# A change to a kernel

A Trainium2 kernel in Tile for eight cores. Each change is traced through the code before it is run; then its result is given, and at the end why.

## The reference

~~~python
import numpy as np
import jax
import jax.numpy as jnp
def _softmax(x, axis=-1):
    return jax.nn.softmax(x, axis=axis)
def _gelu(x):
    return jax.nn.gelu(x, approximate=True)
def _silu(x):
    return jax.nn.silu(x)
def _sigmoid(x):
    return jax.nn.sigmoid(x)
def _layernorm(x, axis=-1, eps=1e-05):
    m = jnp.mean(x, axis=axis, keepdims=True)
    v = jnp.var(x, axis=axis, keepdims=True)
    return (x - m) / jnp.sqrt(v + eps)
def _scatter_add(tgt, idx, src, axis=0):
    return tgt.at[idx].add(src)
def _segment_sum(src, seg, n):
    return jax.ops.segment_sum(src, seg, n)
kernel_name = 'mk_macaron_d1_jaxref_r4_12f82f'
def setup_float32(seed: int=0):
    np.random.seed(seed)
    _w = jnp.asarray
    def _L0_attn_setup():
        import jax, jax.numpy as jnp
        import numpy as np
        import math
        B, T, E, H = (4, 512, 256, 16)
        D = E // H
        rng = jax.random.key(0)
        k1, k2, k3, k4, k5 = jax.random.split(rng, 5)
        scale_w = 1.0 / math.sqrt(E)
        return {'query': jax.random.normal(k1, (B, T, E), jnp.float32), 'key': jax.random.normal(k2, (B, T, E), jnp.float32), 'value': jax.random.normal(k3, (B, T, E), jnp.float32), 'in_proj_weight': jax.random.normal(k4, (3 * E, E), jnp.float32) * scale_w, 'out_proj_weight': jax.random.normal(k5, (E, E), jnp.float32) * scale_w}
    _L0_attn_in = _L0_attn_setup()
    def _L0_ffn_setup():
        import jax, jax.numpy as jnp
        import numpy as np
        E = 8
        K = 2
        D = 256
        B, N = (4, 1024)
        DC = 128
        key = jax.random.key(0)
        ks = jax.random.split(key, 6)
        x = jax.random.normal(ks[0], (B, N, D), jnp.float32)
        cond = jax.random.normal(ks[1], (B, N, DC), jnp.float32)
        mask = jnp.ones((B, N), jnp.float32)
        W_shared = jax.random.normal(ks[2], (D, D), jnp.float32) * 0.02
        W_expert = jax.random.normal(ks[3], (D, D), jnp.float32) * 0.02
        W_gate = jax.random.normal(ks[4], (D, E - 1), jnp.float32) * 0.02
        bias = jnp.zeros((D,), jnp.float32)
        return dict(x=x, cond=cond, mask=mask, W_shared=W_shared, W_expert=W_expert, W_gate=W_gate, bias=bias)
    _L0_ffn_in = _L0_ffn_setup()
    _d = {'L0_attn_query': _L0_attn_in['query'], 'L0_attn_key': _L0_attn_in['key'], 'L0_attn_value': _L0_attn_in['value'], 'L0_attn_in_proj_weight': _L0_attn_in['in_proj_weight'], 'L0_attn_out_proj_weight': _L0_attn_in['out_proj_weight'], 'L0_ffn_cond': _L0_ffn_in['cond'], 'L0_ffn_mask': _L0_ffn_in['mask'], 'L0_ffn_W_shared': _L0_ffn_in['W_shared'], 'L0_ffn_W_expert': _L0_ffn_in['W_expert'], 'L0_ffn_W_gate': _L0_ffn_in['W_gate'], 'L0_ffn_bias': _L0_ffn_in['bias']}
    _x0 = _d['L0_attn_query']
    _d['L0_attn_query'] = jax.random.normal(jax.random.fold_in(jax.random.key(0), 1), (8, 1024, 256), dtype=_x0.dtype)
    del _x0
    return _d
def reference_float32(L0_attn_query, L0_attn_key, L0_attn_value, L0_attn_in_proj_weight, L0_attn_out_proj_weight, L0_ffn_cond, L0_ffn_mask, L0_ffn_W_shared, L0_ffn_W_expert, L0_ffn_W_gate, L0_ffn_bias):
    def _L0_attn_ref(query, key, value, in_proj_weight, out_proj_weight):
        import jax, jax.numpy as jnp
        import numpy as np
        import math
        B, T, E, H = (4, 512, 256, 16)
        D = E // H
        b, t, e = query.shape
        qkv = jnp.einsum('bte,fe->btf', query, in_proj_weight).reshape(b, t, 3, H, D)
        q = jnp.transpose(qkv[:, :, 0], (0, 2, 1, 3))
        k = jnp.transpose(qkv[:, :, 1], (0, 2, 1, 3))
        v = jnp.transpose(qkv[:, :, 2], (0, 2, 1, 3))
        q = q / math.sqrt(D)
        scores = jnp.einsum('bhqd,bhkd->bhqk', q, k)
        pos = jnp.arange(t)
        causal = pos[:, None] >= pos[None, :]
        scores = jnp.where(causal[None, None], scores, jnp.float32(-jnp.inf))
        attn = jax.nn.softmax(scores, axis=-1)
        out = jnp.einsum('bhqk,bhkd->bhqd', attn, v)
        out = jnp.transpose(out, (0, 2, 1, 3)).reshape(b, t, e)
        out = jnp.einsum('bte,fe->btf', out, out_proj_weight)
        return out
    def _L0_ffn_ref(x, cond, mask, W_shared, W_expert, W_gate, bias):
        import jax, jax.numpy as jnp
        import numpy as np
        E = 8
        K = 2
        D = 256
        B, N = (4, 1024)
        DC = 128
        b, n, d = x.shape
        T = b * n
        xf = x.reshape(T, d)
        scores = jax.nn.softmax(xf @ W_gate, axis=-1)
        expert_weights, _ = jax.lax.top_k(scores, K)
        expert_weights = expert_weights / expert_weights.sum(-1, keepdims=True)
        expert_indices = (jnp.arange(T * K) % E).reshape(T, K)
        te = expert_indices.reshape(-1)
        w = expert_weights.reshape(-1)
        capacity = K * T // E
        order = jnp.argsort(te, stable=True)
        sorted_e = te[order]
        hist = jnp.bincount(te, length=E)
        starts = jnp.concatenate([jnp.zeros((1,), hist.dtype), jnp.cumsum(hist)[:-1]])
        pos = jnp.arange(T * K) - starts[sorted_e]
        valid = pos < capacity
        dest = jnp.where(valid, sorted_e * capacity + pos, E * capacity)
        tok = order // K
        gathered = jnp.zeros((E * capacity + 1, d), x.dtype).at[dest].set(xf[tok])
        gathered = gathered[:-1]
        y = gathered @ W_expert.T
        contrib = w[order][:, None] * y[jnp.minimum(dest, E * capacity - 1)]
        moe_out = jnp.zeros((T, d), x.dtype).at[tok].add(jnp.where(valid[:, None], contrib, 0.0))
        shared = xf @ W_shared.T
        out = (shared + moe_out + bias).reshape(b, n, d)
        return out
    x = L0_attn_query
    x = x + 0.5 * _L0_ffn_ref(_layernorm(x, axis=-1), L0_ffn_cond, L0_ffn_mask, L0_ffn_W_shared, L0_ffn_W_expert, L0_ffn_W_gate, L0_ffn_bias)
    x = x + _L0_attn_ref(_layernorm(x, axis=-1), L0_attn_key, L0_attn_value, L0_attn_in_proj_weight, L0_attn_out_proj_weight)
    x = x + 0.5 * _L0_ffn_ref(_layernorm(x, axis=-1), L0_ffn_cond, L0_ffn_mask, L0_ffn_W_shared, L0_ffn_W_expert, L0_ffn_W_gate, L0_ffn_bias)
    return x
_drawn_inputs = setup_float32
def setup_float32(seed=0):
    import zlib
    import numpy as np
    out = dict(_drawn_inputs(seed))
    spreads = {'L0_ffn_bias': (0.0, 0.1)}
    factors = {}
    for name, (base, spread) in spreads.items():
        noise = np.random.default_rng([zlib.crc32(name.encode()), seed]).standard_normal(out[name].shape)
        drawn = base * np.exp(spread * noise) if base else spread * noise
        out[name] = jnp.asarray(drawn.astype(out[name].dtype))
    for name, factor in factors.items():
        out[name] = (out[name] * factor).astype(out[name].dtype)
    return out
def setup_inputs():
    return {k: jnp.asarray(v).astype(jnp.bfloat16) for k, v in setup_float32(0).items()}
def reference(**inputs):
    out = reference_float32(**{k: v.astype(jnp.float32) for k, v in inputs.items()})
    return jax.tree.map(lambda v: v.astype(jnp.bfloat16), out)
~~~

## The kernel

This version passes the check below.

~~~python
from concourse import mybir
import concourse.bass as bass
F32 = mybir.dt.float32
BF = mybir.dt.bfloat16
I32 = mybir.dt.int32
U16 = mybir.dt.uint16
ALU = mybir.AluOpType
ACTF = mybir.ActivationFunctionType
AX = mybir.AxisListType
LIMIT = 64.0
EPS = 1e-5
NT = 8
H = 16
VW = 17
def input_shard_spec():
    return {"L0_attn_query": (("core_a", "core_b", "hbm"), None, None)}
def kernel(tc, ins, outs):
    nc = tc.nc
    x_in = ins["L0_attn_query"]
    out = outs[0]
    with (
        tc.sbuf_pool(name="const", bufs=1) as cp,
        tc.sbuf_pool(name="work", bufs=3) as wp,
        tc.sbuf_pool(name="probs", bufs=4) as pp,
        tc.psum_pool(name="ps_s", bufs=2) as ps_s,
        tc.psum_pool(name="ps_o", bufs=2) as ps_o,
        tc.psum_pool(name="ps_m", bufs=2) as ps_m,
    ):
        x_sb = cp.tile([128, NT, 256], BF, name="x_sb")
        xv = x_in[0].rearrange("(t p) e -> p t e", p=128)
        wse = cp.tile([128, 2, 2, 256], BF, name="wse")
        win = cp.tile([128, 6, 256], BF, name="win")
        wout = cp.tile([128, 2, 256], BF, name="wout")
        nc.sync.dma_start(out=x_sb[:, 0:1, :], in_=xv[:, 0:1, :])
        nc.scalar.dma_start(out=wse[:, 0], in_=ins["L0_ffn_W_shared"].rearrange("(c p) e -> p c e", p=128))
        nc.sync.dma_start(out=wse[:, 1], in_=ins["L0_ffn_W_expert"].rearrange("(c p) e -> p c e", p=128))
        nc.scalar.dma_start(out=win[:], in_=ins["L0_attn_in_proj_weight"].rearrange("(c p) e -> p c e", p=128))
        nc.sync.dma_start(out=x_sb[:, 1:4, :], in_=xv[:, 1:4, :])
        nc.sync.dma_start(out=x_sb[:, 4:8, :], in_=xv[:, 4:8, :])
        nc.scalar.dma_start(out=wout[:], in_=ins["L0_attn_out_proj_weight"].rearrange("(c p) e -> p c e", p=128))
        brow = cp.tile([128, 256], BF, name="brow")
        nc.vector.memset(brow[:], 0.0)
        nc.sync.dma_start(out=brow[0:1, :], in_=ins["L0_ffn_bias"].rearrange("(o e) -> o e", o=1))
        ident = cp.tile([128, 128], BF, name="ident")
        nc.gpsimd.memset(ident[:], 1.0)
        nc.gpsimd.affine_select(out=ident[:], in_=ident[:], pattern=[[-1, 128]], compare_op=ALU.is_equal,
                                fill=0.0, base=0, channel_multiplier=1)
        halfrow = cp.tile([128, 128], BF, name="halfrow")
        nc.gpsimd.memset(halfrow[:], 0.0)
        nc.gpsimd.memset(halfrow[0:1, :], 0.5)
        zeros = cp.tile([128, H * VW], BF, name="zeros")
        nc.gpsimd.memset(zeros[:], 0.0)
        nhalf = cp.tile([128, 1], F32, name="nhalf")
        nc.gpsimd.memset(nhalf[:], -0.5)
        onescol = cp.tile([128, 1], F32, name="onescol")
        nc.gpsimd.memset(onescol[:], 1.0)
        gind = cp.tile([128, 4], F32, name="gind")
        nc.gpsimd.memset(gind[:], 0.0)
        kaux = cp.tile([128, 1], F32, name="kaux")
        nc.gpsimd.memset(kaux[:], 0.0)
        for g in range(4):
            nc.gpsimd.memset(gind[32 * g:32 * g + 32, g:g + 1], 1.0)
            nc.gpsimd.memset(kaux[32 * g:32 * g + 1, :], 1.0)
        qkT = cp.tile([128, 8, NT * 128], BF, name="qkT")
        v_sb = cp.tile([128, NT, H, VW], BF, name="v_sb")
        nc.gpsimd.memset(v_sb[:, :, :, 16:17], 1.0)
        mabs = cp.tile([128, 8, 128], BF, name="mabs")
        nc.vector.memset(mabs[:], 0.0)
        wcT = cp.tile([128, 2, 256], BF, name="wcT")
        wqkT = cp.tile([128, 2, 1024], BF, name="wqkT")
        nc.vector.memset(wqkT[:], 0.0)
        wvT = cp.tile([128, 2, 256], BF, name="wvT")
        woT = cp.tile([128, 2, 256], BF, name="woT")
        pw = ps_m.tile([128, 2, 256], F32, name="pw", tag="m")
        for ec in range(2):
            for fc in range(2):
                for s in range(2):
                    nc.tensor.matmul(pw[:, ec, fc * 128:(fc + 1) * 128], lhsT=wse[:, s, fc, ec * 128:(ec + 1) * 128],
                                     rhs=ident[:], start=(s == 0), stop=(s == 1), skip_group_check=True)
        nc.vector.tensor_scalar(out=wcT[:], in0=pw[:], scalar1=0.5, scalar2=None, op0=ALU.mult)
        def transpose_w(src, fc0):
            p = ps_m.tile([128, 2, 256], BF, name="pwt", tag="m")
            for ec in range(2):
                for fc in range(2):
                    nc.tensor.transpose(p[:, ec, fc * 128:(fc + 1) * 128], src[:, fc0 + fc, ec * 128:(ec + 1) * 128], ident[:])
            return p
        def load_qk_weights():
            for which, scale in ((0, 0.25), (1, 1.0)):
                p = transpose_w(win, 2 * which)
                for ec in range(2):
                    dst = wqkT[:, ec, which * 512:(which + 1) * 512].rearrange("p (h r) -> p h r", r=32)[:, :, 1:17]
                    src = p[:, ec, :].rearrange("p (h d) -> p h d", d=16)
                    nc.vector.tensor_scalar(out=dst, in0=src, scalar1=scale, scalar2=None, op0=ALU.mult)
            p = transpose_w(win, 4)
            nc.scalar.copy(wvT[:], p[:])
        def load_o_weights():
            p = transpose_w(wout, 0)
            nc.vector.tensor_copy(woT[:], p[:])
        def layernorm(src, name):
            st = wp.tile([128, 6], F32, name="st" + name)
            mv = wp.tile([128, 2], F32, name="mv" + name)
            rs = wp.tile([128, 1], F32, name="rs" + name)
            nc.vector.bn_stats(out=st[:], in_=src)
            nc.vector.bn_aggr(out=mv[:], in_=st[:])
            nc.vector.tensor_scalar(out=rs[:], in0=mv[:, 1:2], scalar1=EPS, scalar2=None, op0=ALU.add)
            nc.gpsimd.tensor_tensor(out=rs[:], in0=rs[:], in1=nhalf[:], op=ALU.pow)
            xn = wp.tile([128, 256], BF, name="xn" + name)
            nc.vector.tensor_scalar(out=xn[:], in0=src, scalar1=mv[:, 0:1], scalar2=rs[:], op0=ALU.subtract, op1=ALU.mult)
            return xn
        def transposed(xn, name, eng="v"):
            p = ps_m.tile([128, 2, 128], BF, name="pt" + name, tag="m")
            for ec in range(2):
                nc.tensor.transpose(p[:, ec, :], xn[:, ec * 128:(ec + 1) * 128], ident[:])
            xt = wp.tile([128, 2, 128], BF, name="xt" + name)
            if eng == "s":
                nc.scalar.copy(xt[:], p[:])
            else:
                nc.vector.tensor_copy(xt[:], p[:])
            return xt
        def ffn(src, dst, name, eng="v"):
            xt = transposed(layernorm(src, name), name, eng)
            p = ps_m.tile([128, 256], F32, name="pf" + name, tag="m")
            nc.tensor.matmul(p[:], lhsT=halfrow[:], rhs=brow[:], start=True, stop=False)
            for ec in range(2):
                nc.tensor.matmul(p[:], lhsT=xt[:, ec, :], rhs=wcT[:, ec, :], start=False, stop=(ec == 1))
            nc.vector.tensor_tensor(out=dst, in0=p[:], in1=src, op=ALU.add)
        x1 = [cp.tile([128, 256], F32, name=f"x1_{t}") for t in range(NT)]
        on = [cp.tile([128, 256], BF, name=f"on_{t}") for t in range(NT)]
        def prologue(t):
            eng = "s" if t < 2 else "v"
            ffn(x_sb[:, t, :], x1[t][:], "a", eng)
            if t == 0:
                load_qk_weights()
            xt = transposed(layernorm(x1[t][:], "b"), "b", eng)
            sl = slice(t * 128, (t + 1) * 128)
            for half in range(2):
                p = ps_m.tile([128, 4, 128], F32, name="pqk", tag="m")
                for c in range(4):
                    for ec in range(2):
                        nc.tensor.matmul(p[:, c, :], lhsT=wqkT[:, ec, (half * 4 + c) * 128:(half * 4 + c + 1) * 128],
                                         rhs=xt[:, ec, :], start=(ec == 0), stop=(ec == 1), skip_group_check=True)
                if half == 0:
                    nc.vector.tensor_copy(qkT[:, 0:4, sl], p[:])
                else:
                    nc.vector.tensor_scalar(out=qkT[:, 4:8, sl], in0=p[:], scalar1=kaux[:], scalar2=None, op0=ALU.add)
            pv = ps_m.tile([128, 256], F32, name="pv", tag="m")
            for ec in range(2):
                nc.tensor.matmul(pv[:], lhsT=xt[:, ec, :], rhs=wvT[:, ec, :], start=(ec == 0), stop=(ec == 1))
            nc.vector.tensor_copy(v_sb[:, t, :, 0:16], pv[:].rearrange("p (h d) -> p h d", d=16))
            ab = wp.tile([128, 8, 128], BF, name="ab")
            nc.vector.tensor_scalar(out=ab[:].bitcast(U16), in0=qkT[:, :, sl].bitcast(U16), scalar1=0x7FFF, scalar2=None,
                                    op0=ALU.bitwise_and)
            nc.vector.tensor_tensor(out=mabs[:], in0=mabs[:], in1=ab[:], op=ALU.max)
        def attention(i):
            o = ps_o.tile([128, H, VW], F32, name="o")
            nc.tensor.matmul(o[:].rearrange("p h d -> p (h d)"), lhsT=ident[:], rhs=zeros[:], start=True, stop=False,
                             skip_group_check=True)
            blocks = [(p, j) for p in range(8) for j in range(i + 1)]
            q0 = i * 128
            for c0 in range(0, len(blocks), 4):
                four = blocks[c0:c0 + 4]
                s = ps_s.tile([128, 2, 512], F32, name="s")
                for n, (p, j) in enumerate(four):
                    c = p % 4
                    for r in range(2):
                        g = (p // 4) * 2 + r
                        nc.tensor.matmul(s[:, r, n * 128:(n + 1) * 128],
                                         lhsT=qkT[32 * g:32 * g + 32, 4 + c, j * 128:(j + 1) * 128],
                                         rhs=qkT[32 * g:32 * g + 32, c, q0:q0 + 128], start=True, stop=True,
                                         skip_group_check=True)
                pt = pp.tile([128, 2, 512], BF, name="pt")
                nc.scalar.activation(out=pt[:], in_=s[:], func=ACTF.Exp)
                for n, (p, j) in enumerate(four):
                    if j == i:
                        blk = pt[:, :, n * 128:(n + 1) * 128]
                        nc.gpsimd.affine_select(out=blk, in_=blk, pattern=[[0, 2], [1, 128]], compare_op=ALU.is_ge,
                                                fill=0.0, base=0, channel_multiplier=-1)
                for n, (p, j) in enumerate(four):
                    for r in range(2):
                        h = (p % 4) * 4 + (p // 4) * 2 + r
                        nc.tensor.matmul(o[:, h, :], lhsT=pt[:, r, n * 128:(n + 1) * 128], rhs=v_sb[:, j, h, :],
                                         start=False, stop=(c0 + n == len(blocks) - 1 and r == 1), skip_group_check=True)
            rl = wp.tile([128, H, 1], F32, name="rl")
            nc.vector.reciprocal(rl[:], o[:, :, 16:17])
            nc.vector.tensor_tensor(out=on[i][:].rearrange("p (h d) -> p h d", d=16), in0=o[:, :, 0:16],
                                    in1=rl[:].to_broadcast([128, H, 16]), op=ALU.mult)
        every = [cp.tile([128, 8, 256], BF, name=f"every{t}") for t in range(NT)]
        mine = [cp.tile([128, 256], BF, name=f"mine{t}") for t in range(NT)]
        def post(i):
            xt = transposed(on[i], "c")
            p = ps_m.tile([128, 256], F32, name="py", tag="m")
            for ec in range(2):
                nc.tensor.matmul(p[:], lhsT=xt[:, ec, :], rhs=woT[:, ec, :], start=(ec == 0), stop=(ec == 1))
            x2 = wp.tile([128, 256], F32, name="x2")
            nc.vector.tensor_tensor(out=x2[:], in0=p[:], in1=x1[i][:], op=ALU.add)
            ffn(x2[:], mine[i][:], "d")
        def check_and_shift():
            mx = wp.tile([128, 8], F32, name="mx")
            nc.vector.tensor_reduce(out=mx[:], in_=mabs[:], axis=AX.X, op=ALU.max)
            pr = wp.tile([128, 4], F32, name="pr")
            nc.vector.tensor_tensor(out=pr[:], in0=mx[:, 0:4], in1=mx[:, 4:8], op=ALU.mult)
            pg = wp.tile([128, 4, 4], F32, name="pg")
            nc.vector.tensor_tensor(out=pg[:], in0=pr[:].rearrange("p (c o) -> p c o", o=1).to_broadcast([128, 4, 4]),
                                    in1=gind[:].rearrange("p (o g) -> p o g", o=1).to_broadcast([128, 4, 4]), op=ALU.mult)
            pb = ps_m.tile([1, 16], F32, name="pb", tag="m")
            nc.tensor.matmul(pb[:], lhsT=onescol[:], rhs=pg[:].rearrange("p c g -> p (c g)"), start=True, stop=True)
            bnd = wp.tile([1, 1], F32, name="bnd")
            nc.vector.tensor_reduce(out=bnd[:], in_=pb[:], axis=AX.X, op=ALU.max)
            safe = wp.tile([1, 1], I32, name="safe")
            nc.vector.tensor_scalar(out=safe[:], in0=bnd[:], scalar1=LIMIT, scalar2=None, op0=ALU.is_le)
            flag = nc.values_load(safe[0:1, 0:1], min_val=0, max_val=1)
            with tc.If(flag == 0):
                for i in range(NT):
                    true_max(i)
        def true_max(i):
            q0 = i * 128
            w = (i + 1) * 128
            neg = wp.tile([128, 4, 128], BF, name="neg")
            nc.vector.memset(neg[:], 0.0)
            for h in range(H):
                c, g = divmod(h, 4)
                s = ps_s.tile([128, 2, 512], F32, name="s")
                sf = s[:].rearrange("p a b -> p (a b)")
                for k0 in range(0, w, 512):
                    k1 = min(w, k0 + 512)
                    nc.tensor.matmul(sf[:, k0:k1], lhsT=qkT[32 * g:32 * g + 32, c, q0:q0 + 128],
                                     rhs=qkT[32 * g:32 * g + 32, 4 + c, k0:k1], start=True, stop=True, skip_group_check=True)
                sm = wp.tile([128, 1024], F32, name="sm")
                nc.vector.tensor_copy(sm[:, 0:w], sf[:, 0:w])
                nc.gpsimd.affine_select(out=sm[:, q0:w], in_=sm[:, q0:w], pattern=[[-1, 128]], compare_op=ALU.is_ge,
                                        fill=-3.0e38, base=0, channel_multiplier=1)
                m1 = wp.tile([128, 1], F32, name="m1")
                nc.vector.tensor_reduce(out=m1[:], in_=sm[:, 0:w], axis=AX.X, op=ALU.max)
                nc.vector.tensor_scalar(out=neg[:, c, 32 * g:32 * g + 1], in0=m1[:], scalar1=-1.0, scalar2=None, op0=ALU.mult)
            p = ps_m.tile([128, 4, 128], BF, name="pn", tag="m")
            for c in range(4):
                nc.tensor.transpose(p[:, c, :], neg[:, c, :], ident[:])
            nc.vector.tensor_tensor(out=qkT[:, 0:4, q0:q0 + 128], in0=p[:], in1=qkT[:, 0:4, q0:q0 + 128], op=ALU.add)
        for t in range(NT):
            prologue(t)
        load_o_weights()
        check_and_shift()
        for i in range(NT):
            attention(i)
            post(i)
            with tc.collective(replica_groups=[list(range(8))], shared_outs=[every[i][:]], sems=1) as cc:
                (recv,) = cc.sems
                cc.remote_dma_broadcast_einops(every[i][:], mine[i][:], remote_sem=recv, repeat="R p f -> S p R f")
                cc.wait_inc(recv, 16, acquire=[every[i][:]])
            nc.sync.dma_start(out=out[:, i * 128:(i + 1) * 128, :].rearrange("r p f -> p r f"), in_=every[i][:])
~~~

## The check

Each version is built for the chip and then run in the instruction-level simulator with its race detector on. The run must end, and the outputs must be finite and agree with the reference within bounds. A version can fail by a data race, a semaphore race, a deadlock, NaN or inf, wrong values, a read of memory that it has not written, or a refusal by the build. The simulator fills memory that was never written with NaN and refuses most reads of bytes that still belong to an earlier tile. Tile gives a tile its slot at its first write; tiles of one tag take their slots in the order in which the code first writes them, while other ready work may be reordered; a deadlock over slots is found when the kernel is built.

## Change 1, to the kernel above

~~~diff
--- before.py
+++ after.py
@@ -12,6 +12,8 @@
 NT = 8
 H = 16
 VW = 17
+LEAD = 2
+CHECK_AFTER = 3
 def input_shard_spec():
     return {"L0_attn_query": (("core_a", "core_b", "hbm"), None, None)}
 def kernel(tc, ins, outs):
@@ -31,72 +33,81 @@
         wse = cp.tile([128, 2, 2, 256], BF, name="wse")
         win = cp.tile([128, 6, 256], BF, name="win")
         wout = cp.tile([128, 2, 256], BF, name="wout")
+        hb = cp.tile([128, 256], BF, name="hb")
+        nc.sync.dma_start(out=wse[:, 0], in_=ins["L0_ffn_W_shared"].rearrange("(c p) e -> p c e", p=128))
+        nc.scalar.dma_start(out=wse[:, 1], in_=ins["L0_ffn_W_expert"].rearrange("(c p) e -> p c e", p=128))
         nc.sync.dma_start(out=x_sb[:, 0:1, :], in_=xv[:, 0:1, :])
-        nc.scalar.dma_start(out=wse[:, 0], in_=ins["L0_ffn_W_shared"].rearrange("(c p) e -> p c e", p=128))
-        nc.sync.dma_start(out=wse[:, 1], in_=ins["L0_ffn_W_expert"].rearrange("(c p) e -> p c e", p=128))
-        nc.scalar.dma_start(out=win[:], in_=ins["L0_attn_in_proj_weight"].rearrange("(c p) e -> p c e", p=128))
-        nc.sync.dma_start(out=x_sb[:, 1:4, :], in_=xv[:, 1:4, :])
+        nc.scalar.dma_start(out=win[:, 0:4], in_=ins["L0_attn_in_proj_weight"][0:512, :].rearrange("(c p) e -> p c e", p=128))
+        nc.sync.dma_start(out=hb[:], in_=ins["L0_ffn_bias"].rearrange("(o e) -> o e", o=1).to_broadcast([128, 256]))
+        nc.sync.dma_start(out=x_sb[:, 1:2, :], in_=xv[:, 1:2, :])
+        nc.scalar.dma_start(out=win[:, 4:6], in_=ins["L0_attn_in_proj_weight"][512:768, :].rearrange("(c p) e -> p c e", p=128))
+        nc.sync.dma_start(out=x_sb[:, 2:4, :], in_=xv[:, 2:4, :])
         nc.sync.dma_start(out=x_sb[:, 4:8, :], in_=xv[:, 4:8, :])
-        nc.scalar.dma_start(out=wout[:], in_=ins["L0_attn_out_proj_weight"].rearrange("(c p) e -> p c e", p=128))
-        brow = cp.tile([128, 256], BF, name="brow")
-        nc.vector.memset(brow[:], 0.0)
-        nc.sync.dma_start(out=brow[0:1, :], in_=ins["L0_ffn_bias"].rearrange("(o e) -> o e", o=1))
+        nc.sync.dma_start(out=wout[:], in_=ins["L0_attn_out_proj_weight"].rearrange("(c p) e -> p c e", p=128))
         ident = cp.tile([128, 128], BF, name="ident")
         nc.gpsimd.memset(ident[:], 1.0)
         nc.gpsimd.affine_select(out=ident[:], in_=ident[:], pattern=[[-1, 128]], compare_op=ALU.is_equal,
                                 fill=0.0, base=0, channel_multiplier=1)
-        halfrow = cp.tile([128, 128], BF, name="halfrow")
-        nc.gpsimd.memset(halfrow[:], 0.0)
-        nc.gpsimd.memset(halfrow[0:1, :], 0.5)
+        nhalf = cp.tile([128, 1], F32, name="nhalf")
+        nc.gpsimd.memset(nhalf[:], -0.5)
+        hmask = cp.tile([128, 8, 128], BF, name="hmask")
+        nc.gpsimd.memset(hmask[:], 1.0)
+        nc.gpsimd.affine_select(out=hmask[:], in_=hmask[:], pattern=[[-16, 8], [0, 128]], compare_op=ALU.is_ge,
+                                fill=0.0, base=0, channel_multiplier=1)
+        nc.gpsimd.affine_select(out=hmask[:], in_=hmask[:], pattern=[[16, 8], [0, 128]], compare_op=ALU.is_ge,
+                                fill=0.0, base=15, channel_multiplier=-1)
         zeros = cp.tile([128, H * VW], BF, name="zeros")
         nc.gpsimd.memset(zeros[:], 0.0)
-        nhalf = cp.tile([128, 1], F32, name="nhalf")
-        nc.gpsimd.memset(nhalf[:], -0.5)
-        onescol = cp.tile([128, 1], F32, name="onescol")
-        nc.gpsimd.memset(onescol[:], 1.0)
-        gind = cp.tile([128, 4], F32, name="gind")
-        nc.gpsimd.memset(gind[:], 0.0)
-        kaux = cp.tile([128, 1], F32, name="kaux")
-        nc.gpsimd.memset(kaux[:], 0.0)
-        for g in range(4):
-            nc.gpsimd.memset(gind[32 * g:32 * g + 32, g:g + 1], 1.0)
-            nc.gpsimd.memset(kaux[32 * g:32 * g + 1, :], 1.0)
-        qkT = cp.tile([128, 8, NT * 128], BF, name="qkT")
+        ones = cp.tile([128, 128], F32, name="ones")
+        nc.gpsimd.memset(ones[:], 1.0)
+        NQ = NT
+        qm = [cp.tile([128, 2, 8, 128], BF, name=f"qm{n}") for n in range(NQ)]
+        for n in range(2, NQ):
+            nc.gpsimd.memset(qm[n][:].bitcast(mybir.dt.uint32), 0)
+        qkT = cp.tile([128, 4, NT * 128], BF, name="qkT")
         v_sb = cp.tile([128, NT, H, VW], BF, name="v_sb")
         nc.gpsimd.memset(v_sb[:, :, :, 16:17], 1.0)
-        mabs = cp.tile([128, 8, 128], BF, name="mabs")
-        nc.vector.memset(mabs[:], 0.0)
+        mabs = cp.tile([128, 4, 128], BF, name="mabs")
+        hmaskf = cp.tile([128, 8], F32, name="hmaskf")
+        nc.gpsimd.tensor_copy(hmaskf[:], hmask[:, :, 0])
+        hb2 = cp.tile([128, 256], BF, name="hb2")
+        nc.gpsimd.tensor_scalar(out=hb2[:], in0=hb[:], scalar1=0.5, scalar2=None, op0=ALU.mult)
         wcT = cp.tile([128, 2, 256], BF, name="wcT")
-        wqkT = cp.tile([128, 2, 1024], BF, name="wqkT")
-        nc.vector.memset(wqkT[:], 0.0)
+        wqkT = cp.tile([128, 2, 512], BF, name="wqkT")
         wvT = cp.tile([128, 2, 256], BF, name="wvT")
         woT = cp.tile([128, 2, 256], BF, name="woT")
-        pw = ps_m.tile([128, 2, 256], F32, name="pw", tag="m")
-        for ec in range(2):
-            for fc in range(2):
-                for s in range(2):
-                    nc.tensor.matmul(pw[:, ec, fc * 128:(fc + 1) * 128], lhsT=wse[:, s, fc, ec * 128:(ec + 1) * 128],
-                                     rhs=ident[:], start=(s == 0), stop=(s == 1), skip_group_check=True)
-        nc.vector.tensor_scalar(out=wcT[:], in0=pw[:], scalar1=0.5, scalar2=None, op0=ALU.mult)
+        wsum = cp.tile([128, 2, 256], F32, name="wsum")
+        wcen = cp.tile([128, 2, 256], BF, name="wcen")
+        wmean = cp.tile([128, 2], F32, name="wmean")
+        nc.vector.tensor_tensor(out=wsum[:], in0=wse[:, 0], in1=wse[:, 1], op=ALU.add)
+        nc.vector.tensor_reduce(out=wmean[:], in_=wsum[:], axis=AX.X, op=ALU.add)
+        nc.vector.tensor_scalar(out=wmean[:], in0=wmean[:], scalar1=1.0 / 256, scalar2=None, op0=ALU.mult)
+        for fc in range(2):
+            nc.vector.tensor_scalar(out=wcen[:, fc], in0=wsum[:, fc], scalar1=wmean[:, fc:fc + 1], scalar2=0.5,
+                                    op0=ALU.subtract, op1=ALU.mult)
         def transpose_w(src, fc0):
             p = ps_m.tile([128, 2, 256], BF, name="pwt", tag="m")
             for ec in range(2):
                 for fc in range(2):
                     nc.tensor.transpose(p[:, ec, fc * 128:(fc + 1) * 128], src[:, fc0 + fc, ec * 128:(ec + 1) * 128], ident[:])
             return p
-        def load_qk_weights():
-            for which, scale in ((0, 0.25), (1, 1.0)):
-                p = transpose_w(win, 2 * which)
-                for ec in range(2):
-                    dst = wqkT[:, ec, which * 512:(which + 1) * 512].rearrange("p (h r) -> p h r", r=32)[:, :, 1:17]
-                    src = p[:, ec, :].rearrange("p (h d) -> p h d", d=16)
-                    nc.vector.tensor_scalar(out=dst, in0=src, scalar1=scale, scalar2=None, op0=ALU.mult)
+        nc.scalar.copy(wcT[:], transpose_w(wcen, 0)[:])
+        def load_qkv_weights():
+            p = transpose_w(win, 0)
+            nc.scalar.mul(wqkT[:, :, 0:256], p[:], 0.25)
+            p = transpose_w(win, 2)
+            nc.scalar.copy(wqkT[:, :, 256:512], p[:])
             p = transpose_w(win, 4)
             nc.scalar.copy(wvT[:], p[:])
         def load_o_weights():
             p = transpose_w(wout, 0)
             nc.vector.tensor_copy(woT[:], p[:])
-        def layernorm(src, name):
+        def evac(out_ap, in_ap, eng):
+            if eng == "s":
+                nc.scalar.copy(out_ap, in_ap)
+            else:
+                nc.vector.tensor_copy(out_ap, in_ap)
+        def stats(src, name):
             st = wp.tile([128, 6], F32, name="st" + name)
             mv = wp.tile([128, 2], F32, name="mv" + name)
             rs = wp.tile([128, 1], F32, name="rs" + name)
@@ -104,147 +115,174 @@
             nc.vector.bn_aggr(out=mv[:], in_=st[:])
             nc.vector.tensor_scalar(out=rs[:], in0=mv[:, 1:2], scalar1=EPS, scalar2=None, op0=ALU.add)
             nc.gpsimd.tensor_tensor(out=rs[:], in0=rs[:], in1=nhalf[:], op=ALU.pow)
-            xn = wp.tile([128, 256], BF, name="xn" + name)
-            nc.vector.tensor_scalar(out=xn[:], in0=src, scalar1=mv[:, 0:1], scalar2=rs[:], op0=ALU.subtract, op1=ALU.mult)
-            return xn
-        def transposed(xn, name, eng="v"):
+            return mv, rs
+        def transposed(src, name, eng):
             p = ps_m.tile([128, 2, 128], BF, name="pt" + name, tag="m")
             for ec in range(2):
-                nc.tensor.transpose(p[:, ec, :], xn[:, ec * 128:(ec + 1) * 128], ident[:])
+                nc.tensor.transpose(p[:, ec, :], src[:, ec * 128:(ec + 1) * 128], ident[:])
             xt = wp.tile([128, 2, 128], BF, name="xt" + name)
-            if eng == "s":
-                nc.scalar.copy(xt[:], p[:])
-            else:
-                nc.vector.tensor_copy(xt[:], p[:])
+            evac(xt[:], p[:], eng)
             return xt
-        def ffn(src, dst, name, eng="v"):
-            xt = transposed(layernorm(src, name), name, eng)
+        def ffn(src, dst, name, eng):
+            _, rs = stats(src, name)
+            xt = transposed(src, name, eng)
+            xb = wp.tile([128, 256], F32, name="xb" + name)
+            nc.gpsimd.tensor_tensor(out=xb[:], in0=src, in1=hb2[:], op=ALU.add)
             p = ps_m.tile([128, 256], F32, name="pf" + name, tag="m")
-            nc.tensor.matmul(p[:], lhsT=halfrow[:], rhs=brow[:], start=True, stop=False)
-            for ec in range(2):
-                nc.tensor.matmul(p[:], lhsT=xt[:, ec, :], rhs=wcT[:, ec, :], start=False, stop=(ec == 1))
-            nc.vector.tensor_tensor(out=dst, in0=p[:], in1=src, op=ALU.add)
-        x1 = [cp.tile([128, 256], F32, name=f"x1_{t}") for t in range(NT)]
+            for ec in range(2):
+                nc.tensor.matmul(p[:], lhsT=xt[:, ec, :], rhs=wcT[:, ec, :], start=(ec == 0), stop=(ec == 1))
+            nc.vector.scalar_tensor_tensor(out=dst, in0=p[:], scalar=rs[:], in1=xb[:], op0=ALU.mult, op1=ALU.add)
+        x1 = [cp.tile([128, 256], BF, name=f"x1_{t}") for t in range(NT)]
         on = [cp.tile([128, 256], BF, name=f"on_{t}") for t in range(NT)]
         def prologue(t):
             eng = "s" if t < 2 else "v"
             ffn(x_sb[:, t, :], x1[t][:], "a", eng)
             if t == 0:
-                load_qk_weights()
-            xt = transposed(layernorm(x1[t][:], "b"), "b", eng)
+                load_qkv_weights()
+            mv, rs = stats(x1[t][:], "b")
+            xn = wp.tile([128, 256], BF, name="xn")
+            nc.vector.tensor_scalar(out=xn[:], in0=x1[t][:], scalar1=mv[:, 0:1], scalar2=rs[:], op0=ALU.subtract, op1=ALU.mult)
+            xt = transposed(xn, "b", eng)
             sl = slice(t * 128, (t + 1) * 128)
-            for half in range(2):
-                p = ps_m.tile([128, 4, 128], F32, name="pqk", tag="m")
-                for c in range(4):
-                    for ec in range(2):
-                        nc.tensor.matmul(p[:, c, :], lhsT=wqkT[:, ec, (half * 4 + c) * 128:(half * 4 + c + 1) * 128],
-                                         rhs=xt[:, ec, :], start=(ec == 0), stop=(ec == 1), skip_group_check=True)
-                if half == 0:
-                    nc.vector.tensor_copy(qkT[:, 0:4, sl], p[:])
-                else:
-                    nc.vector.tensor_scalar(out=qkT[:, 4:8, sl], in0=p[:], scalar1=kaux[:], scalar2=None, op0=ALU.add)
+            p = ps_m.tile([128, 4, 128], F32, name="pqk", tag="m")
+            for c in range(4):
+                for ec in range(2):
+                    nc.tensor.matmul(p[:, c, :], lhsT=wqkT[:, ec, c * 128:(c + 1) * 128],
+                                     rhs=xt[:, ec, :], start=(ec == 0), stop=(ec == 1), skip_group_check=True)
+            nc.vector.tensor_copy(qkT[:, 0:2, sl], p[:, 0:2, :])
+            evac(qkT[:, 2:4, sl], p[:, 2:4, :], eng)
+            q = qm[t % NQ]
+            if t < 2:
+                for c in range(2):
+                    nc.vector.tensor_tensor(out=q[:, c], in0=qkT[:, c:c + 1, sl].to_broadcast([128, 8, 128]), in1=hmask[:], op=ALU.mult)
+            else:
+                for s in range(8):
+                    nc.sync.dma_start(out=q[16 * s:16 * s + 16, :, s, :], in_=qkT[16 * s:16 * s + 16, 0:2, sl])
             pv = ps_m.tile([128, 256], F32, name="pv", tag="m")
             for ec in range(2):
                 nc.tensor.matmul(pv[:], lhsT=xt[:, ec, :], rhs=wvT[:, ec, :], start=(ec == 0), stop=(ec == 1))
-            nc.vector.tensor_copy(v_sb[:, t, :, 0:16], pv[:].rearrange("p (h d) -> p h d", d=16))
-            ab = wp.tile([128, 8, 128], BF, name="ab")
-            nc.vector.tensor_scalar(out=ab[:].bitcast(U16), in0=qkT[:, :, sl].bitcast(U16), scalar1=0x7FFF, scalar2=None,
-                                    op0=ALU.bitwise_and)
-            nc.vector.tensor_tensor(out=mabs[:], in0=mabs[:], in1=ab[:], op=ALU.max)
+            evac(v_sb[:, t, :, 0:16], pv[:].rearrange("p (h d) -> p h d", d=16), eng)
+            if t == 0:
+                nc.vector.tensor_scalar(out=mabs[:].bitcast(U16), in0=qkT[:, :, sl].bitcast(U16), scalar1=0x7FFF, scalar2=None,
+                                        op0=ALU.bitwise_and)
+            else:
+                ab = wp.tile([128, 4, 128], BF, name="ab")
+                nc.vector.tensor_scalar(out=ab[:].bitcast(U16), in0=qkT[:, :, sl].bitcast(U16), scalar1=0x7FFF, scalar2=None,
+                                        op0=ALU.bitwise_and)
+                nc.vector.tensor_tensor(out=mabs[:], in0=mabs[:], in1=ab[:], op=ALU.max)
+        safe = cp.tile([128, 1], I32, name="safe")
+        def normalise(o, dst):
+            rl = wp.tile([128, H, 1], F32, name="rl")
+            nc.vector.reciprocal(rl[:], o[:, :, 16:17])
+            nc.vector.tensor_tensor(out=dst.rearrange("p (h d) -> p h d", d=16), in0=o[:, :, 0:16],
+                                    in1=rl[:].to_broadcast([128, H, 16]), op=ALU.mult)
         def attention(i):
             o = ps_o.tile([128, H, VW], F32, name="o")
             nc.tensor.matmul(o[:].rearrange("p h d -> p (h d)"), lhsT=ident[:], rhs=zeros[:], start=True, stop=False,
                              skip_group_check=True)
-            blocks = [(p, j) for p in range(8) for j in range(i + 1)]
-            q0 = i * 128
-            for c0 in range(0, len(blocks), 4):
-                four = blocks[c0:c0 + 4]
-                s = ps_s.tile([128, 2, 512], F32, name="s")
-                for n, (p, j) in enumerate(four):
-                    c = p % 4
-                    for r in range(2):
-                        g = (p // 4) * 2 + r
-                        nc.tensor.matmul(s[:, r, n * 128:(n + 1) * 128],
-                                         lhsT=qkT[32 * g:32 * g + 32, 4 + c, j * 128:(j + 1) * 128],
-                                         rhs=qkT[32 * g:32 * g + 32, c, q0:q0 + 128], start=True, stop=True,
-                                         skip_group_check=True)
-                pt = pp.tile([128, 2, 512], BF, name="pt")
-                nc.scalar.activation(out=pt[:], in_=s[:], func=ACTF.Exp)
-                for n, (p, j) in enumerate(four):
+            q = qm[i % NQ]
+            js = [i] + list(range(i))
+            for n, j in enumerate(js):
+                for c in range(2):
+                    s = ps_s.tile([128, 8, 128], F32, name="s")
+                    for hh in range(2):
+                        nc.tensor.matmul(s[:, 4 * hh:4 * hh + 4, :], lhsT=qkT[:, 2 + c, j * 128:(j + 1) * 128],
+                                         rhs=q[:, c, 4 * hh:4 * hh + 4, :], start=True, stop=True)
+                    pt = pp.tile([128, 8, 128], BF, name="pt")
+                    nc.scalar.activation(out=pt[:], in_=s[:], func=ACTF.Exp)
                     if j == i:
-                        blk = pt[:, :, n * 128:(n + 1) * 128]
-                        nc.gpsimd.affine_select(out=blk, in_=blk, pattern=[[0, 2], [1, 128]], compare_op=ALU.is_ge,
+                        nc.gpsimd.affine_select(out=pt[:], in_=pt[:], pattern=[[0, 8], [1, 128]], compare_op=ALU.is_ge,
                                                 fill=0.0, base=0, channel_multiplier=-1)
-                for n, (p, j) in enumerate(four):
-                    for r in range(2):
-                        h = (p % 4) * 4 + (p // 4) * 2 + r
-                        nc.tensor.matmul(o[:, h, :], lhsT=pt[:, r, n * 128:(n + 1) * 128], rhs=v_sb[:, j, h, :],
-                                         start=False, stop=(c0 + n == len(blocks) - 1 and r == 1), skip_group_check=True)
-            rl = wp.tile([128, H, 1], F32, name="rl")
-            nc.vector.reciprocal(rl[:], o[:, :, 16:17])
-            nc.vector.tensor_tensor(out=on[i][:].rearrange("p (h d) -> p h d", d=16), in0=o[:, :, 0:16],
-                                    in1=rl[:].to_broadcast([128, H, 16]), op=ALU.mult)
+                    for h in range(8):
+                        nc.tensor.matmul(o[:, c * 8 + h, :], lhsT=pt[:, h, :], rhs=v_sb[:, j, c * 8 + h, :],
+                                         start=False, stop=(n == i and c == 1 and h == 7), skip_group_check=True)
+            if i <= CHECK_AFTER:
+                normalise(o, on[i][:])
+            else:
+                onf = wp.tile([128, 256], BF, name="onf")
+                normalise(o, onf[:])
+                nc.vector.copy_predicated(on[i][:], safe[:].to_broadcast([128, 256]), onf[:])
         every = [cp.tile([128, 8, 256], BF, name=f"every{t}") for t in range(NT)]
         mine = [cp.tile([128, 256], BF, name=f"mine{t}") for t in range(NT)]
         def post(i):
-            xt = transposed(on[i], "c")
+            xt = transposed(on[i], "c", "v")
             p = ps_m.tile([128, 256], F32, name="py", tag="m")
             for ec in range(2):
                 nc.tensor.matmul(p[:], lhsT=xt[:, ec, :], rhs=woT[:, ec, :], start=(ec == 0), stop=(ec == 1))
-            x2 = wp.tile([128, 256], F32, name="x2")
+            x2 = wp.tile([128, 256], BF, name="x2")
             nc.vector.tensor_tensor(out=x2[:], in0=p[:], in1=x1[i][:], op=ALU.add)
-            ffn(x2[:], mine[i][:], "d")
-        def check_and_shift():
-            mx = wp.tile([128, 8], F32, name="mx")
+            ffn(x2[:], mine[i][:], "d", "v")
+        def bound_check():
+            mx = wp.tile([128, 4], F32, name="mx")
             nc.vector.tensor_reduce(out=mx[:], in_=mabs[:], axis=AX.X, op=ALU.max)
-            pr = wp.tile([128, 4], F32, name="pr")
-            nc.vector.tensor_tensor(out=pr[:], in0=mx[:, 0:4], in1=mx[:, 4:8], op=ALU.mult)
-            pg = wp.tile([128, 4, 4], F32, name="pg")
-            nc.vector.tensor_tensor(out=pg[:], in0=pr[:].rearrange("p (c o) -> p c o", o=1).to_broadcast([128, 4, 4]),
-                                    in1=gind[:].rearrange("p (o g) -> p o g", o=1).to_broadcast([128, 4, 4]), op=ALU.mult)
-            pb = ps_m.tile([1, 16], F32, name="pb", tag="m")
-            nc.tensor.matmul(pb[:], lhsT=onescol[:], rhs=pg[:].rearrange("p c g -> p (c g)"), start=True, stop=True)
-            bnd = wp.tile([1, 1], F32, name="bnd")
+            pr = wp.tile([128, 2, 1], F32, name="pr")
+            nc.vector.tensor_tensor(out=pr[:, :, 0], in0=mx[:, 0:2], in1=mx[:, 2:4], op=ALU.mult)
+            pg = wp.tile([128, 2, 8], F32, name="pg")
+            nc.vector.tensor_tensor(out=pg[:], in0=pr[:].to_broadcast([128, 2, 8]),
+                                    in1=hmaskf[:].rearrange("p (o g) -> p o g", o=1).to_broadcast([128, 2, 8]), op=ALU.mult)
+            pb = ps_m.tile([128, 16], F32, name="pb", tag="m")
+            nc.tensor.matmul(pb[:], lhsT=ones[:], rhs=pg[:].rearrange("p c g -> p (c g)"), start=True, stop=True)
+            bnd = wp.tile([128, 1], F32, name="bnd")
             nc.vector.tensor_reduce(out=bnd[:], in_=pb[:], axis=AX.X, op=ALU.max)
-            safe = wp.tile([1, 1], I32, name="safe")
             nc.vector.tensor_scalar(out=safe[:], in0=bnd[:], scalar1=LIMIT, scalar2=None, op0=ALU.is_le)
+        def exact_if_unsafe():
             flag = nc.values_load(safe[0:1, 0:1], min_val=0, max_val=1)
             with tc.If(flag == 0):
                 for i in range(NT):
-                    true_max(i)
-        def true_max(i):
-            q0 = i * 128
-            w = (i + 1) * 128
-            neg = wp.tile([128, 4, 128], BF, name="neg")
-            nc.vector.memset(neg[:], 0.0)
+                    exact_attention(i)
+        def exact_attention(i):
+            q0, w = i * 128, (i + 1) * 128
+            o = ps_o.tile([128, H, VW], F32, name="o")
             for h in range(H):
-                c, g = divmod(h, 4)
-                s = ps_s.tile([128, 2, 512], F32, name="s")
+                c, s8 = divmod(h, 8)
+                qs = wp.tile([128, 128], BF, name="qs")
+                nc.vector.tensor_scalar(out=qs[:], in0=qkT[:, c, q0:q0 + 128], scalar1=hmaskf[:, s8:s8 + 1], scalar2=None, op0=ALU.mult)
+                s = ps_s.tile([128, 8, 128], F32, name="s")
                 sf = s[:].rearrange("p a b -> p (a b)")
                 for k0 in range(0, w, 512):
                     k1 = min(w, k0 + 512)
-                    nc.tensor.matmul(sf[:, k0:k1], lhsT=qkT[32 * g:32 * g + 32, c, q0:q0 + 128],
-                                     rhs=qkT[32 * g:32 * g + 32, 4 + c, k0:k1], start=True, stop=True, skip_group_check=True)
+                    nc.tensor.matmul(sf[:, k0:k1], lhsT=qs[:], rhs=qkT[:, 2 + c, k0:k1], start=True, stop=True)
                 sm = wp.tile([128, 1024], F32, name="sm")
                 nc.vector.tensor_copy(sm[:, 0:w], sf[:, 0:w])
                 nc.gpsimd.affine_select(out=sm[:, q0:w], in_=sm[:, q0:w], pattern=[[-1, 128]], compare_op=ALU.is_ge,
                                         fill=-3.0e38, base=0, channel_multiplier=1)
                 m1 = wp.tile([128, 1], F32, name="m1")
                 nc.vector.tensor_reduce(out=m1[:], in_=sm[:, 0:w], axis=AX.X, op=ALU.max)
-                nc.vector.tensor_scalar(out=neg[:, c, 32 * g:32 * g + 1], in0=m1[:], scalar1=-1.0, scalar2=None, op0=ALU.mult)
-            p = ps_m.tile([128, 4, 128], BF, name="pn", tag="m")
-            for c in range(4):
-                nc.tensor.transpose(p[:, c, :], neg[:, c, :], ident[:])
-            nc.vector.tensor_tensor(out=qkT[:, 0:4, q0:q0 + 128], in0=p[:], in1=qkT[:, 0:4, q0:q0 + 128], op=ALU.add)
-        for t in range(NT):
-            prologue(t)
-        load_o_weights()
-        check_and_shift()
-        for i in range(NT):
-            attention(i)
-            post(i)
+                nc.vector.tensor_scalar(out=m1[:], in0=m1[:], scalar1=-1.0, scalar2=None, op0=ALU.mult)
+                pe = wp.tile([128, 1024], BF, name="pe")
+                nc.scalar.activation(out=pe[:, 0:w], in_=sm[:, 0:w], func=ACTF.Exp, bias=m1[:])
+                pT = ps_m.tile([128, 8, 128], BF, name="pT", tag="m")
+                for j in range(i + 1):
+                    nc.tensor.transpose(pT[:, j, :], pe[:, j * 128:(j + 1) * 128], ident[:])
+                pt = pp.tile([128, 8, 128], BF, name="pt")
+                nc.vector.tensor_copy(pt[:, 0:i + 1, :], pT[:, 0:i + 1, :])
+                for j in range(i + 1):
+                    nc.tensor.matmul(o[:, h, :], lhsT=pt[:, j, :], rhs=v_sb[:, j, h, :], start=(j == 0), stop=(j == i),
+                                     skip_group_check=True)
+            normalise(o, on[i][:])
+        def send(i):
             with tc.collective(replica_groups=[list(range(8))], shared_outs=[every[i][:]], sems=1) as cc:
                 (recv,) = cc.sems
                 cc.remote_dma_broadcast_einops(every[i][:], mine[i][:], remote_sem=recv, repeat="R p f -> S p R f")
                 cc.wait_inc(recv, 16, acquire=[every[i][:]])
             nc.sync.dma_start(out=out[:, i * 128:(i + 1) * 128, :].rearrange("r p f -> p r f"), in_=every[i][:])
+        for i in range(CHECK_AFTER + 1, NT):
+            nc.gpsimd.memset(on[i][:], 0.0)
+        for t in range(LEAD):
+            prologue(t)
+        done = 0
+        for i in range(CHECK_AFTER + 1):
+            lead = LEAD + 2 * i
+            for t in range(lead, min(NT, lead + 2)):
+                prologue(t)
+            attention(i)
+        load_o_weights()
+        bound_check()
+        exact_if_unsafe()
+        for i in range(CHECK_AFTER + 1):
+            post(i)
+            send(i)
+        for i in range(CHECK_AFTER + 1, NT):
+            attention(i)
+            post(i)
+            send(i)
~~~

### Trace

1. Hunks in order.
 - Constants LEAD and CHECK_AFTER are added.
 - Loads are reordered over the sync and scalar queues, `win` is split in two, and `hb` is a broadcast bias load.
 - `hmask`, `ones`, eight `qm` tiles, `hmaskf` and `hb2` are new; `qkT` shrinks to 4 chunks, `mabs` to [128,4,128] and `wqkT` to 512 columns.
 - The weights are row-centred in `wsum`, `wmean` and `wcen`.
 - `ffn` drops the normalised copy and scales by `rs` after the matmul; `x1` and `x2` become BF.
 - `prologue` fills `qm[t]` by VectorE for t<2 and by eight sync DMAs otherwise.
 - `attention` uses K=128 masked queries and a predicated copy for i>3.
 - The bound check comes after four attentions; `exact_attention` replaces `true_max`; `send` is split out.

2. FFN algebra. Is the mean taken over the right axis? `wsum[p, fc, e]` holds row f = fc*128+p, and `axis=AX.X` sums over e, the input index. Since sum_e (x_e - m)W[f,e] = sum_e x_e (W[f,e] - mean_e W[f,:]), centring replaces the subtraction. `scalar1=wmean[:, fc:fc + 1], scalar2=0.5` gives half of the centred row. In `scalar_tensor_tensor`, p*rs + xb has token on the partition for both `rs` and p. `xb` is src + 0.5*bias through `hb2`. The two routing weights sum to 1 and every slot is within capacity, so adding W_shared and W_expert still holds.

3. Operands there. `in0=p[:]` is the only PSUM tensor of that instruction; `rs` and `xb` are SBUF. The GpSimd add reads `src` and `hb2`, both SBUF, as does the `hb2` scale. `wmean` is F32, so the reduction does not accumulate in bf16. Rounding `x1` and `x2` to bf16 costs about 2^-9 relative at each residual, on an output that is itself bf16.

4. Head layout. `wqkT` columns 0:256 are 0.25*q and 256:512 are k. Chunk c holds heads 8c..8c+7, 16 rows each. `hmask[p,s]` is kept where p-16s >= 0 and 16s+15-p >= 0: s=0 gives 0..15, s=3 gives 48..63, s=7 gives 112..127. The score matmul has lhsT of 128 keys and rhs `q[:, c, 4*hh:4*hh+4, :]`, N=512. Rows of other heads meet zeros in q. The output head is c*8+h, the same index as `v_sb[:, j, c * 8 + h, :]`.

5. Are all bytes of `qm` written before being read? For n=0,1 the two `tensor_tensor` calls cover c=0,1 and all eight s. For n=2..7 the memset covers the whole tile as uint32 ([128,2,8,64]), and the DMAs then write rows 16s..16s+15 at slot s, shape [16,2,128] on both sides. The eight destinations are disjoint and dim 0 alone carries the partitions. A DMA reads `qkT[..., 0:2, sl]` after VectorE wrote it in the same prologue; these are tracked tile accesses, so waits are generated. NQ=8 means no `qm` tile is refilled.

6. Loop order. Prologues 0,1 run first; i=0 has lead 2, so prologues 2,3 then attention 0; i=1 runs 4,5; i=2 runs 6,7; i=3 has lead 8, none. Attention 3 needs keys 0..3, done by i=0. `bound_check` follows all eight prologues, so `mabs` is complete; t=0 writes it outright and t=1..7 take the maximum.

7. Accumulation in `o`. The zeros matmul spans 272 columns (1088 bytes, one bank) with start=True, setting the bits everywhere; all later ones have start=False. For i=0, js=[0], stop falls at n=0,c=1,h=7; for i=3, js=[3,0,1,2], stop at n=3; for i=7, n=7. The diagonal is masked by 1*q - key >= 0 over all eight heads. In `exact_attention` each head's start=True clears the bank's bits, but the earlier head is already finished and its data stay, as the Trainium skill's PSUM page says of `first_mm`.

8. PSUM space. `s` is 4096 bytes, 2 banks x 2 bufs = 4; `o` takes 2; tag "m" takes 2, and `pT` is 8*128*2 = 2048 bytes, one bank. The total is 8 of 8. Each half hh fills exactly one bank.

9. SBUF space. The constants include `qm` 32768 and `every` 32768 bytes, about 115 KB in all; work is roughly 14 KB x 3 and probs 2048 x 4. Near 165 KB, well below 208 KiB.

10. Could slots of tag "m" cycle? In prologue 0 the order is pta, pf, three pwt, ptb, pqk, pv. Each is read by an instruction that needs nothing written later under the same tag. The `pqk` tile is read by VectorE and, for t<2, ScalarE; same-bank accesses are serialised by Tile. Inside the If, `o`, `pt` and `pT` are each consumed before their successors need the slot.

11. The bound. `pg[p,c,g]` = pr*hmaskf, and the ones matmul sums per head onto all 128 partitions, so `safe` is [128,1]. The estimate per head is about 16 * 0.25 * 3.3 * 3.3, roughly 44, below 64: the If body is skipped, and the scores cannot overflow exp. Attentions 0..3 before the check are overwritten in the If if it were unsafe.

12. `copy_predicated(on[i], safe broadcast, onf)`. Does `on[i]` hold data? `nc.gpsimd.memset(on[i][:], 0.0)` for i=4..7 comes first. The mask is I32 with step 0 over 256, the data BF, all SBUF from partition 0, so the start-quadrant rule on VectorE inputs holds. The Trainium skill does not say whether mask and data widths may differ; this stays the least supported operand.

13. `send` keeps the earlier collective body, with one `every[i]` and `mine[i]` per i. Four sends now come back to back, but no buffer is shared between them and each waits for its own 16. The sync DMAs for `qm` sit behind all loads and before the output stores, so no queue waits on something queued behind it.

14. Weighing: no fault was followed to a failure. The riskiest new access is the partial DMA fill of `qm[2..7]`, closed by the full memset and the tracked writes; next is the mixed-width predicated copy, a possible refusal. The forecast is that the version passes.

Verdict before the run: it passes the check (chance of passing: 82 in 100).

### Result

The version passed the check.

## Why change 1 passed

A near version gave wrong values:

~~~text
AssertionError: relative error 1.255810e-01 > 2e-2
assert 0.12558100471539818 < 0.02
~~~

From that version to this one:

~~~diff
--- before.py
+++ after.py
@@ -61,8 +61,8 @@
         ones = cp.tile([128, 128], F32, name="ones")
         nc.gpsimd.memset(ones[:], 1.0)
-        NQ = 3
+        NQ = NT
         qm = [cp.tile([128, 2, 8, 128], BF, name=f"qm{n}") for n in range(NQ)]
-        for n in range(NQ):
-            nc.gpsimd.memset(qm[n][:], 0.0)
+        for n in range(2, NQ):
+            nc.gpsimd.memset(qm[n][:].bitcast(mybir.dt.uint32), 0)
         qkT = cp.tile([128, 4, NT * 128], BF, name="qkT")
         v_sb = cp.tile([128, NT, H, VW], BF, name="v_sb")
~~~

The change could most easily have broken in the masked-query tiles. `prologue(t)` fills `qm[t % NQ]`, `attention(i)` reads `qm[i % NQ]`, and the new order runs prologues 0 to 3 before attention 0, 4 and 5 before attention 1, and 6 and 7 before attention 2. `NQ = NT` keeps it right: eight tiles, each filled for one block only.

The near version has `NQ = 3`. Prologue 3 rewrites `qm[0]` before attention 0 reads it, so block 0 uses block 3's queries. By the same count attentions 1, 2, 3 and 4 read the queries of blocks 4, 5, 6 and 7. Attentions 5, 6 and 7 find their own. Tile orders conflicting accesses as the code writes them, so this is no race: the values are finite but come from a later block's queries, which fits `relative error 1.255810e-01 > 2e-2`. The rule comes from the code's order together with Tile's dependency tracking.

The narrowed memset, `for n in range(2, NQ)`, is also sound: for `t < 2` the two VectorE multiplies by `hmask` write every byte of `qm[0]` and `qm[1]`. For the others, the zeros come from the memset and the eight DMAs add the head rows.

On a chip. No chip run of this version is shown, and a pass in the simulator leaves that open.

The trace in hindsight. Step 5 decided it with "NQ=8 means no `qm` tile is refilled", and step 6 counted the order that makes this necessary; step 14 ranked the partial fill of the same tiles instead of their reuse.

Step 13 is false in "Four sends now come back to back": the loop is `post(i)` then `send(i)`, so a post stands between any two. Its "each waits for its own 16" is also false: `cc.wait_inc` only declares the count, and the later read of `every[i]`, the output DMA, waits for it.

Step 11's figure of 44 is an estimate. The pass settles step 12's doubt about mask and data widths for the checker only.

To carry over. When producers are moved several blocks ahead of their consumers through a ring indexed by `% NQ`, list which block last wrote each slot before every read. Ordered accesses to a reused tile give wrong values without any race report.
